# A change to a kernel

A Trainium2 kernel in raw Bass. Each change is traced through the code before it is run; then its result is given, and at the end why.

## The kernel

This version passes the check below. Lines that stand in the diff are not repeated here, as marked.

~~~python
from contextlib import ExitStack
# ... lines 2 to 8 stand in the diff
ACT = mybir.ActivationFunctionType
# ... lines 10 to 16 stand in the diff
    FEATS = NF + 1
    PAIRS = FEATS * NF // 2
    H1, H2 = w2.shape
    TILES = B // P
    BODY = 4
    BLOCKS = TILES // BODY
    assert D == P and w1.shape[0] == 2 * D + PAIRS and TILES == BODY * BLOCKS
    HOT = [f for f in range(NF) if tables[f].shape[0] == HOT_TABLE][-MAX_HOT:]
# ... lines 25 to 42 stand in the diff
    COLS = FEATS - 1
    Q = -(-COLS // PER_GROUP)
# ... lines 45 to 51 stand in the diff
        def ps(name, shape, dt=F32):
            return ctx.enter_context(nc.psum_tensor(name, shape, dt))
        def sem(name):
            return ctx.enter_context(nc.semaphore(name))
        idx = sb("idx", [P, TILES + 2, NF], I32)
        idx_slot = sb("idx_slot", [P, 2, NF], I32)
# ... lines 58 to 87 stand in the diff
        idx_pad_zero = sem("idx_pad_zero")
        gathered = [sem(f"gathered{s}") for s in range(2)]
        dense_landed = [sem(f"dense_landed{s}") for s in range(2)]
        w_landed = sem("w_landed")
        wd_landed = sem("wd_landed")
        bias_landed = sem("bias_landed")
        ones_set = sem("ones_set")
        ident_ready = sem("ident_ready")
        pads_zero = sem("pads_zero")
        wz_zero = sem("wz_zero")
        wd_summed = sem("wd_summed")
        turned = sem("turned")
        evac = [sem("evac_dve"), sem("evac_act")]
        gram_done = sem("gram_done")
        z_dve = sem("z_dve")
        z_act = sem("z_act")
        h_done = sem("h_done")
        h_ready = sem("h_ready")
        y_done = sem("y_done")
        y_copied = sem("y_copied")
# ... lines 108 to 115 stand in the diff
        hot_idx_turned = sem("hot_idx_turned")
        hot_idxT_ready = sem("hot_idxT_ready")
        pick_ready = sem("pick_ready")
# ... lines 119 to 126 stand in the diff
            out = []
            row = D
            for f in range(COLS):
                for j in range(PER_GROUP):
                    c0 = f + (j - f) % PER_GROUP
                    n = -(-(COLS - c0) // PER_GROUP)
                    if n <= 0:
                        continue
                    r0 = row + c0 - f
                    src = w1[r0:r0 + PER_GROUP * (n - 1) + 1:PER_GROUP, :]
                    part = ROWS * j + f
                    dst = wz[part:part + 1, c0 // PER_GROUP:c0 // PER_GROUP + n, :]
                    out.append((dst, src.rearrange("(o q) n -> o q n", o=1)))
                row += COLS - f
            return out
        LOADS = wz_loads()
        N_W = 16 * len(LOADS)
        @block.sync
        def _(sp):
            sp.dma_start(idx[:, 0:TILES, :], ids.rearrange("(p t) f -> p t f", t=TILES)).then_inc(idx_landed, 16)
# ... lines 147 to 165 stand in the diff
            sp.wait_ge(y_stored, 16)
        @block.gpsimd
        def _(pool):
            pool.memset(ones[:], 1.0).then_inc(ones_set, 1)
            pool.wait_ge(ones_set, 1)
            pool.affine_select(out=ident[:], in_=ones[:], compare_op=ALU.is_equal, fill=0.0, base=0,
                               pattern=[[-1, P]], channel_multiplier=1).then_inc(ident_ready, 1)
            pool.iota(row_of[:], [[1, HOT_ROWS]], base=0, channel_multiplier=HOT_ROWS,
                      allow_small_or_imprecise_dtypes=True).then_inc(rows_numbered, 1)
            with pool.Fori(0, TILES // 2) as u:
                for slot in range(2):
                    pool.wait_ge(idx_copied, 2 * u + slot + 1)
                    pool.sem_inc(slots_begun, 1)
                    for c, f in enumerate(COLD):
                        pool.indirect_dma_start(
# ... lines 181 to 256 stand in the diff
                    for tile in range(2):
                        for c in range(M2):
                            last = pe.matmul(h_ps[:, tile:tile + 1], h2[:, c, P * tile:P * (tile + 1)],
# ... lines 260 to 279 stand in the diff
                c = t // 4
                last = pe.transpose(g_ps[c // 2][0:NH, c % 2, P * (t % 4):P * (t % 4 + 1)], hot_idx[:, t, :],
                                    ident[:])
# ... lines 283 to 298 stand in the diff
            with pe.Fori(1, BLOCKS) as b:
                for slot in range(BODY):
                    step(b, slot)
            step(BLOCKS, 0, do_turn=False)
# ... lines 303 to 324 stand in the diff
                    last = copy(zz[ROWS * j:ROWS * (j + 1), s, :, :, 0:nq],
                                g[ROWS * s:ROWS * (s + 1), :, :, s, j:j + PER_GROUP * (nq - 1) + 1:PER_GROUP])
            last.then_inc(done, 1)
        @block.vector
        def _(dve):
            dve.memset(idx[:, TILES:, :], 0).then_inc(idx_pad_zero, 1)
            dve.wait_ge(idx_landed, 16)
            for slot in range(2):
                dve.tensor_copy(idx_slot[:, slot, :], idx[:, slot, :]).then_inc(idx_copied, 1)
            for h, f in enumerate(HOT):
                last = dve.tensor_copy(hot_idx[:, :, h], idx[:, 0:TILES, f])
# ... lines 336 to 454 stand in the diff
                    step(b, slot)
            step(BLOCKS, 0, do_turn=False)
            step(BLOCKS, 1, do_turn=False, prev=False)
def kernel(**inputs):
    import numpy as _np
    import concourse.bacc as _bacc
    from concourse import mybir as _mybir
    from concourse.bass_utils import run_bass_kernel_spmd as _run
    nc = _bacc.Bacc("TRN2", target_bir_lowering=False, num_devices=1)
    arrays, aps = {}, {}
    for name, value in inputs.items():
        a = _np.ascontiguousarray(value)
        arrays[f"in_{name}"] = a
        aps[name] = nc.dram_tensor(f"in_{name}", a.shape, _mybir.dt.from_np(a.dtype), kind="ExternalInput").ap()
    n_tables = aps["ids"].shape[1]
    y = nc.dram_tensor("out_y", (aps["ids"].shape[0], 1), _mybir.dt.float32, kind="ExternalOutput").ap()
    dlrm_tower(nc, aps["r_dense_features"], aps["ids"], [aps[f"tbl_{f}"] for f in range(n_tables)],
               aps["W_top1"], aps["b_top1"], aps["W_top2"], aps["b_top2"], aps["W_top3"], y)
    r = _run(nc, [arrays], core_ids=[0])
    return r.results[0]["out_y"]
~~~

## The check

Each version is built for the chip and then run in the instruction-level simulator with its race detector on. The run must end, and the outputs must be finite and agree with the reference within bounds. A version can fail by a data race, a semaphore race, a deadlock, NaN or inf, wrong values, a read of memory that it has not written, or a refusal by the build. The simulator fills memory that was never written with NaN and refuses most reads of bytes that still belong to an earlier tile.

## Change 1, to the kernel above

~~~diff
--- before.py
+++ after.py
@@ -2,7 +2,7 @@
 import concourse.bass as bass
 from concourse import mybir
 F32 = mybir.dt.float32
-BF16 = mybir.dt.bfloat16
+F32R = mybir.dt.float32r
 F16 = mybir.dt.float16
 I32 = mybir.dt.int32
 ALU = mybir.AluOpType
@@ -10,7 +10,7 @@
 P = 128
 HOT_TABLE = 1000
 HOT_ROWS = 8
-MAX_HOT = 5
+MAX_HOT = 6
 def dlrm_tower(nc, dense, ids, tables, w1, b1, w2, b2, w3, y):
     B, D = dense.shape
     NF = len(tables)
@@ -25,18 +25,16 @@
     COLD = [f for f in range(NF) if f not in HOT]
     NH, NC = len(HOT), len(COLD)
     HOT_P = HOT_TABLE // HOT_ROWS
-    PARTS = 3
+    HOT_AT_ONCE = 4
     ROWS = 32
     PER_GROUP = P // ROWS
-    TURNED = [0] + [f + 1 for f in COLD]
-    TRUNS = []
-    for at, f in enumerate(TURNED):
-        if TRUNS and len(TRUNS[-1]) < 4 and TRUNS[-1][-1][1] == f - 1:
-            TRUNS[-1].append((at, f))
-        else:
-            TRUNS.append([(at, f)])
-    TG = len(TRUNS)
-    PITCH = ROWS
+    RUN = 4
+    RUNS = [list(range(f, min(f + RUN, FEATS))) for f in range(0, FEATS, RUN)]
+    TG = len(RUNS)
+    SLOT_OF = {0: 0, **{f + 1: c + 1 for c, f in enumerate(COLD)}}
+    HOT_OF = {f + 1: h for h, f in enumerate(HOT)}
+    TC = sum(not all(f in HOT_OF for f in run) for run in RUNS)
+    assert all(f in HOT_OF for run in RUNS[TC:] for f in run)
     BANK_GROUPS = 4
     PIECES = P // (PER_GROUP * BANK_GROUPS)
     PAIRS_OF_BANKS = PIECES // 2
@@ -45,7 +43,8 @@
     UNIT = 2 * P
     M1, M2 = H1 // P, H2 // P
     HUSES = M1 + M2
-    assert TG <= PIECES and NH < PIECES and TG % 2 == 0 and PITCH >= FEATS
+    K1 = Q + 1
+    assert TG <= PIECES and 4 < NH <= 2 * HOT_AT_ONCE and ROWS >= FEATS
     with ExitStack() as ctx:
         def sb(name, shape, dt=F32):
             return ctx.enter_context(nc.sbuf_tensor(name, shape, dt))
@@ -58,30 +57,40 @@
         emb = sb("emb", [P, 2, NC + 1, D])
         ones = sb("ones", [P, P])
         ident = sb("ident", [P, P])
-        xT = sb("xT", [P, BODY * P * PITCH])
+        xT = sb("xT", [P, 2, P, ROWS])
         denseT = sb("denseT", [P, 2, UNIT])
-        z = sb("z", [P, 2, Q, UNIT])
-        wz = sb("wz", [P, Q, H1])
-        wd = sb("wd", [P, 2, H1])
-        w2s = sb("w2s", [P, M1, H2])
+        hot = sb("hot", [HOT_P, NH, 2, HOT_ROWS, D], F32R)
+        onehot = [sb(f"onehot{i}", [HOT_P, HOT_ROWS, P], F32R) for i in range(2)]
+        row_of = sb("row_of", [HOT_P, HOT_ROWS])
+        hot_idx = sb("hot_idx", [P, TILES, NH])
+        hot_idxT = sb("hot_idxT", [P, B], F16)
+        pick = sb("pick", [P, NH, P], F16)
+        with nc.sbuf_tensor("stage", [HOT_P, 2, HOT_ROWS * D], F32) as stage:
+            pass
+        z = sb("z", [P, Q, UNIT])
+        z_high = sb("z_high", [P, K1, UNIT], F32R)
+        z_low = sb("z_low", [P, K1, UNIT], F32R)
+        with nc.sbuf_tensor("wz", [P, K1, H1], F32) as wz:
+            pass
+        wz_low = sb("wz_low", [P, K1, H1], F32R)
+        wz_high = sb("wz_high", [P, K1, H1], F32R)
+        wd2 = sb("wd2", [P, H1])
+        with nc.sbuf_tensor("w2s", [P, M1, H2], F32) as w2s:
+            pass
+        w2_low = sb("w2_low", [P, M1, H2], F32R)
+        w2_high = sb("w2_high", [P, M1, H2], F32R)
         w3s = sb("w3s", [P, M2])
         b1s = sb("b1s", [P, M1])
         b2s = sb("b2s", [P, M2])
-        h1 = sb("h1", [P, M1, UNIT])
+        h1 = sb("h1", [P, 2, UNIT])
+        h1_high = sb("h1_high", [P, M1, UNIT], F32R)
+        h1_low = sb("h1_low", [P, M1, UNIT], F32R)
         h2 = sb("h2", [P, M2, UNIT])
         y_sb = sb("y_sb", [P, TILES])
-        hot = sb("hot", [HOT_P, NH, PARTS, HOT_ROWS, D], BF16)
-        onehot = [sb(f"onehot{i}", [HOT_P, HOT_ROWS, UNIT], BF16) for i in range(2)]
-        row_of = sb("row_of", [HOT_P, HOT_ROWS])
-        hot_idx = sb("hot_idx", [P, TILES, NH])
-        hot_idxT = sb("hot_idxT", [NH, B], F16)
-        pick = sb("pick", [NH, NH, P], F16)
-        hot_idx_all = sb("hot_idx_all", [P, NH, B], F16)
-        stage = [z[0:HOT_P, i, 0:HOT_ROWS * D // UNIT, :].rearrange("p a b -> p (a b)") for i in range(2)]
         t_ps = [ps(f"t_ps{i}", [P, 4, P]) for i in range(2)]
         g_ps = [ps(f"g_ps{i}", [P, 2, 512]) for i in range(2)]
         h_ps = ps("h_ps", [P, 512])
-        o_ps = ps("o_ps", [P, 512])
+        s_ps = ps("s_ps", [P, HOT_AT_ONCE, P])
         idx_landed = sem("idx_landed")
         idx_copied = sem("idx_copied")
         slots_begun = sem("slots_begun")
@@ -108,8 +117,6 @@
         y_stored = sem("y_stored")
         table_landed = [sem(f"table_landed{i}") for i in range(2)]
         high_cut = sem("high_cut")
-        rest_cut = sem("rest_cut")
-        mid_cut = sem("mid_cut")
         parts_cut = sem("parts_cut")
         rows_numbered = sem("rows_numbered")
         hot_idx_ready = sem("hot_idx_ready")
@@ -119,8 +126,14 @@
         spread = sem("spread")
         spread_kept = [sem("spread_kept_dve"), sem("spread_kept_act")]
         onehot_ready = sem("onehot_ready")
-        hot_done = sem("hot_done")
-        hot_kept = sem("hot_kept")
+        looked_up = sem("looked_up")
+        hot_idxT_zero = sem("hot_idxT_zero")
+        hot_spread = sem("hot_spread")
+        wz_high_cut = sem("wz_high_cut")
+        weights_cut = sem("weights_cut")
+        z_high_cut = sem("z_high_cut")
+        z_cut = sem("z_cut")
+        h_low_cut = sem("h_low_cut")
         block = ctx.enter_context(nc.Block())
         dense_tiles = dense.rearrange("(p t) d -> p t d", t=TILES)
         def wz_loads():
@@ -147,19 +160,27 @@
             def load_dense(t, slot):
                 sp.dma_start(emb[:, slot, 0, :], dense_tiles[:, bass.ds(t, 1), :].rearrange("p o d -> p (o d)")
                              ).then_inc(dense_landed[slot], 16)
+            def load_weights(n, of):
+                for dst, src in LOADS[n::of]:
+                    sp.dma_start(dst, src).then_inc(w_landed, 16)
             for slot in range(2):
                 load_dense(slot, slot)
             for h, f in enumerate(HOT):
                 if h >= 2:
                     sp.wait_ge(parts_cut, h - 1)
-                sp.dma_start(stage[h % 2], tables[f].rearrange("(p k) d -> p (k d)", k=HOT_ROWS)
+                sp.dma_start(stage[:, h % 2, :], tables[f].rearrange("(p k) d -> p (k d)", k=HOT_ROWS)
                              ).then_inc(table_landed[h % 2], 16)
-            sp.wait_ge(wz_zero, 1)
-            for dst, src in LOADS[::2]:
-                sp.dma_start(dst, src).then_inc(w_landed, 16)
-            with sp.Fori(1, TILES // 2) as u:
+                if h == 0:
+                    sp.wait_ge(wz_zero, 1)
+                if h < 5:
+                    load_weights(h, 7)
+            for slot in range(2):
+                sp.wait_ge(turned, TC * (slot + 1))
+                load_dense(2 + slot, slot)
+                load_weights(5 + slot, 7)
+            with sp.Fori(2, TILES // 2) as u:
                 for slot in range(2):
-                    sp.wait_ge(turned, TG * (2 * (u - 1) + slot + 1))
+                    sp.wait_ge(turned, TC * (2 * (u - 1) + slot + 1))
                     load_dense(2 * u + slot, slot)
             sp.wait_ge(y_copied, TILES // 2)
             sp.dma_start(y.rearrange("(p t) o -> p (t o)", t=TILES), y_sb[:]).then_inc(y_stored, 16)
@@ -181,76 +202,95 @@
                             emb[:, slot, c + 1, :], None, tables[f][:, :],
                             bass.IndirectOffsetOnAxis(ap=idx_slot[:, slot, f:f + 1], axis=0)
                         ).then_inc(gathered[slot], 16)
-        def features(slot):
-            return xT[:, slot * P * PITCH:(slot + 1) * P * PITCH].rearrange("d (s f) -> d s f", f=PITCH)
+        def groups_before(parity, b, slot):
+            return TG * BODY // 2 * b + (TG * slot + 1 - parity) // 2
         @block.tensor
         def _(pe):
-            def turn(b, slot, i):
+            def spread_hot(b, slot, c, first):
+                t = BODY * b + slot
+                if not (first and c == 0):
+                    pe.wait_ge(onehot_ready, NH * t + HOT_AT_ONCE * c)
+                for h in range(HOT_AT_ONCE * c, min(HOT_AT_ONCE * (c + 1), NH)):
+                    last = pe.matmul(s_ps[:, h % HOT_AT_ONCE, :], pick[:, h, :],
+                                     hot_idxT[:, bass.ds(P * t, P)], start=True, stop=True)
+                last.then_inc(hot_spread, 1)
+            def look_up(out, b, slot, h, first):
+                v = NH * (BODY * b + slot) + h
+                if first:
+                    pe.wait_ge(parts_cut, h + 1)
+                pe.wait_ge(onehot_ready, v + 1)
+                par = (NH * slot + h) % 2
+                for part in (1, 0):
+                    for k in range(HOT_ROWS):
+                        last = pe.matmul(out, hot[:, h, part, k, :], onehot[par][:, k, :],
+                                         start=(part == 1 and k == 0), stop=(part == 0 and k == HOT_ROWS - 1))
+                return last.then_inc(looked_up, 1)
+            def turn(b, slot, i, first):
                 k = TG * slot + i
                 if i == 0:
                     pe.wait_ge(dense_landed[slot % 2], 16 * (2 * b + slot // 2 + 1))
                     pe.wait_ge(gathered[slot % 2], 16 * NC * (2 * b + slot // 2 + 1))
                 if not (isinstance(b, int) and b == 0 and k < 2):
                     pe.wait_ge(evac[k % 2], TG * BODY // 2 * b + k // 2)
-                for n, (at, f) in enumerate(TRUNS[i]):
-                    last = pe.transpose(t_ps[k % 2][:, n, :], emb[:, slot % 2, at, :], ident[:])
-                last.then_inc(turned, 1)
+                for f in sorted(RUNS[i], key=lambda f: f not in HOT_OF):
+                    out = t_ps[k % 2][:, f - RUNS[i][0], :]
+                    if f in HOT_OF:
+                        h = HOT_OF[f]
+                        last = look_up(out, b, slot, h, first)
+                        if h == HOT_AT_ONCE - 2:
+                            spread_hot(b, slot, 1, first)
+                    else:
+                        last = pe.transpose(out, emb[:, slot % 2, SLOT_OF[f], :], ident[:])
+                if not all(f in HOT_OF for f in RUNS[i]):
+                    last.then_inc(turned, 1)
             def gram(b, slot, i, first):
                 m = PAIRS_OF_BANKS * slot + i // 2
                 if i == 0:
-                    pe.wait_ge(evac[0], TG // 2 * (BODY * b + slot + 1))
-                    pe.wait_ge(evac[1], TG // 2 * (BODY * b + slot + 1))
-                    pe.wait_ge(hot_kept, NH * (2 * b + slot // 2 + 1))
+                    for parity in range(2):
+                        pe.wait_ge(evac[parity], groups_before(parity, b, slot + 1))
                 if i % 2 == 0 and not (first and i < 4):
                     pe.wait_ge(z_dve, PAIRS_OF_BANKS * BODY * b + m - 1)
                     pe.wait_ge(z_act, PAIRS_OF_BANKS * BODY * b + m - 1)
-                x = features(slot)
+                x = xT[:, slot % 2]
+                w = PER_GROUP * COLS
                 for n in range(BANK_GROUPS):
                     s0 = PER_GROUP * (BANK_GROUPS * i + n)
-                    w = PER_GROUP * COLS
-                    last = pe.matmul(g_ps[m % 2][:, i % 2, n * w:(n + 1) * w], x[:, s0:s0 + PER_GROUP, :].rearrange("d s f -> d (s f)"),
+                    last = pe.matmul(g_ps[m % 2][:, i % 2, n * w:(n + 1) * w],
+                                     x[:, s0:s0 + PER_GROUP, :].rearrange("d s f -> d (s f)"),
                                      x[:, s0:s0 + PER_GROUP, 1:FEATS], start=True, stop=True)
                 if i % 2 == 1:
                     last.then_inc(gram_done, 1)
-            def look_up(b, half, h, first):
-                v = NH * (2 * b + half) + h
-                par = (NH * half + h) % 2
-                if first:
-                    pe.wait_ge(parts_cut, h + 1)
-                pe.wait_ge(onehot_ready, v + 1)
-                if not (first and h == 0):
-                    pe.wait_ge(hot_kept, v)
-                for part in range(PARTS):
-                    for k in range(HOT_ROWS):
-                        last = pe.matmul(o_ps[:, 0:UNIT], hot[:, h, part, k, :], onehot[par][:, k, :],
-                                         start=(part == 0 and k == 0),
-                                         stop=(part == PARTS - 1 and k == HOT_ROWS - 1))
-                last.then_inc(hot_done, 1)
+            def in_parts(out, w_high, w_low, x_high, x_low, start, stop):
+                pe.matmul(out, w_low, x_high, start=start, stop=False)
+                pe.matmul(out, w_high, x_low, start=False, stop=False)
+                return pe.matmul(out, w_high, x_high, start=False, stop=stop)
             def layers(b, half, i, first):
-                n0 = HUSES * (2 * b + half)
+                u = 2 * b + half
+                n0 = HUSES * u
                 out = h_ps[:, 0:UNIT]
                 if i < M1:
                     if i == 0:
                         if first:
-                            pe.wait_ge(w_landed, N_W)
-                            pe.wait_ge(wd_summed, 1)
+                            pe.wait_ge(weights_cut, 2)
                             pe.wait_ge(bias_landed, 64)
                         else:
-                            pe.wait_ge(y_copied, 2 * b + half)
-                        pe.wait_ge(z_dve, 2 * PAIRS_OF_BANKS * (2 * b + half + 1))
-                        pe.wait_ge(z_act, 2 * PAIRS_OF_BANKS * (2 * b + half + 1))
+                            pe.wait_ge(y_copied, u)
+                        pe.wait_ge(z_cut, u + 1)
                     if not (first and i == 0):
                         pe.wait_ge(h_ready, n0 + i)
-                    for q in range(Q):
-                        pe.matmul(out, wz[:, q, P * i:P * (i + 1)], z[:, half, q, :], start=(q == 0), stop=False)
-                    pe.matmul(out, wd[:, 0, P * i:P * (i + 1)], denseT[:, half, :], start=False,
-                              stop=True).then_inc(h_done, 1)
+                    cols = slice(P * i, P * (i + 1))
+                    for q in range(K1):
+                        last = in_parts(out, wz_high[:, q, cols], wz_low[:, q, cols], z_high[:, q, :],
+                                        z_low[:, q, :], q == 0, q == K1 - 1)
+                    last.then_inc(h_done, 1)
                 elif i < M1 + M2:
-                    c = i - M1
+                    cols = slice(P * (i - M1), P * (i - M1 + 1))
                     pe.wait_ge(h_ready, n0 + i)
+                    if i == M1:
+                        pe.wait_ge(h_low_cut, M1 * (u + 1))
                     for k in range(M1):
-                        last = pe.matmul(out, w2s[:, k, P * c:P * (c + 1)], h1[:, k, :],
-                                         start=(k == 0), stop=(k == M1 - 1))
+                        last = in_parts(out, w2_high[:, k, cols], w2_low[:, k, cols], h1_high[:, k, :],
+                                        h1_low[:, k, :], k == 0, k == M1 - 1)
                     last.then_inc(h_done, 1)
                 elif i == PIECES - 1:
                     pe.wait_ge(h_ready, n0 + HUSES)
@@ -260,20 +300,21 @@
                                              w3s[:, c:c + 1], start=(c == 0), stop=(c == M2 - 1))
                     last.then_inc(y_done, 1)
             def step(b, slot, do_turn=True, prev=True, unit=True):
+                first = isinstance(b, int) and b == 0
+                if do_turn:
+                    spread_hot(b, slot, 0, first and slot == 0)
                 for i in range(PIECES):
                     if do_turn and i < TG:
-                        turn(b, slot, i)
+                        turn(b, slot, i, first and slot == 0)
                     if prev:
                         if slot:
-                            gram(b, slot - 1, i, isinstance(b, int) and b == 0 and slot == 1)
+                            gram(b, slot - 1, i, first and slot == 1)
                         else:
                             gram(b - 1, BODY - 1, i, False)
-                    if do_turn and slot % 2 == 0 and 1 <= i <= NH:
-                        look_up(b, slot // 2, i - 1, isinstance(b, int) and b == 0 and slot == 0)
                     if unit and slot == 1:
                         layers(b - 1, 1, i, False)
                     if unit and slot == 3:
-                        layers(b, 0, i, isinstance(b, int) and b == 0)
+                        layers(b, 0, i, first)
             pe.wait_ge(ident_ready, 1)
             pe.wait_ge(hot_idx_ready, 1)
             for t in range(TILES):
@@ -283,16 +324,8 @@
             last.then_inc(hot_idx_turned, 1)
             pe.wait_ge(hot_idxT_ready, 1)
             pe.wait_ge(pick_ready, 1)
-            for h in range(NH):
-                for c in range(4):
-                    if h:
-                        pe.wait_ge(spread_kept[c % 2], 2 * (h - 1) + c // 2 + 1)
-                    pe.matmul(g_ps[c // 2][:, c % 2, :], pick[:, h, :], hot_idxT[:, 512 * c:512 * (c + 1)],
-                              start=True, stop=True).then_inc(spread, 1)
             step(0, 0, prev=False)
             pe.wait_ge(pads_zero, 1)
-            pe.wait_ge(spread_kept[0], 2 * NH)
-            pe.wait_ge(spread_kept[1], 2 * NH)
             step(0, 1, unit=False)
             step(0, 2)
             step(0, 3)
@@ -303,22 +336,25 @@
             step(BLOCKS, 1, do_turn=False, prev=False)
         def copy_turned(engine, b, slot, i, copy):
             k = TG * slot + i
-            engine.wait_ge(turned, TG * BODY * b + k + 1)
-            n, f0 = len(TRUNS[i]), TRUNS[i][0][1]
+            if RUNS[i][0] in HOT_OF and all(f in HOT_OF for f in RUNS[i]):
+                engine.wait_ge(looked_up, NH * (BODY * b + slot) + HOT_OF[RUNS[i][-1]] + 1)
+            else:
+                engine.wait_ge(turned, TC * (BODY * b + slot) + i + 1)
+            n, f0 = len(RUNS[i]), RUNS[i][0]
             if i == 0:
                 half, tile = slot // 2, slot % 2
                 copy(denseT[:, half, P * tile:P * (tile + 1)], t_ps[k % 2][:, 0, :])
-            copy(features(slot)[:, :, f0:f0 + n].rearrange("d s f -> d f s"),
+            copy(xT[:, slot % 2, :, f0:f0 + n].rearrange("d s f -> d f s"),
                  t_ps[k % 2][:, 0:n, :]).then_inc(evac[k % 2], 1)
         def copy_pairs(engine, b, slot, i, copy, members, done):
             m = PAIRS_OF_BANKS * slot + i // 2
-            half, tile = slot // 2, slot % 2
+            tile = slot % 2
             engine.wait_ge(gram_done, PAIRS_OF_BANKS * BODY * b + m + 1)
             w = PER_GROUP * COLS
             g = g_ps[m % 2][:, :, 0:BANK_GROUPS * w].rearrange("r e (n s c) -> r e n s c", n=BANK_GROUPS, s=PER_GROUP)
             size = 2 * PER_GROUP * BANK_GROUPS
             s0 = P * tile + size * (i // 2)
-            zz = z[:, half, :, s0:s0 + size].rearrange("r q (e n s) -> r s e n q", e=2, s=PER_GROUP)
+            zz = z[:, :, s0:s0 + size].rearrange("r q (e n s) -> r s e n q", e=2, s=PER_GROUP)
             for s in members:
                 for j in range(PER_GROUP):
                     nq = -(-(COLS - j) // PER_GROUP)
@@ -336,119 +372,144 @@
             last.then_inc(hot_idx_ready, 1)
             dve.wait_ge(ident_ready, 1)
             for h in range(NH):
-                last = dve.tensor_copy(pick[:, h, :], ident[0:NH, h:h + 1].to_broadcast([NH, P]))
+                last = dve.tensor_copy(pick[:, h, :], ident[:, h:h + 1].to_broadcast([P, P]))
             last.then_inc(pick_ready, 1)
+            dve.memset(hot_idxT[:], 0.0).then_inc(hot_idxT_zero, 1)
             dve.memset(wz[:], 0.0).then_inc(wz_zero, 1)
             for h in range(NH):
                 part = hot[:, h].rearrange("p a k d -> p a (k d)")
                 dve.wait_ge(high_cut, h + 1)
-                dve.tensor_tensor(stage[h % 2], stage[h % 2], part[:, 0, :], ALU.subtract).then_inc(rest_cut, 1)
-                dve.wait_ge(mid_cut, h + 1)
-                dve.tensor_tensor(part[:, 2, :], stage[h % 2], part[:, 1, :], ALU.subtract).then_inc(parts_cut, 1)
-                for c in (0, 2):
-                    dve.wait_ge(spread, 4 * h + c + 1)
-                    dve.tensor_copy(hot_idx_all[:, h, 512 * c:512 * (c + 1)],
-                                    g_ps[c // 2][:, c % 2, :]).then_inc(spread_kept[0], 1)
+                dve.tensor_tensor(part[:, 1, :], stage[:, h % 2, :], part[:, 0, :].bitcast(F32),
+                                  ALU.subtract).then_inc(parts_cut, 1)
             dve.wait_ge(idx_pad_zero, 1)
-            for slot in range(BODY):
-                dve.memset(features(slot)[:, :, FEATS:PITCH], 0.0)
+            dve.memset(xT[:, :, :, FEATS:ROWS], 0.0)
             dve.wait_ge(parts_cut, NH)
-            dve.memset(z[2 * ROWS:P, :, Q - 1, :], 0.0).then_inc(pads_zero, 1)
-            def one_hot(b, half, h, first):
-                v = NH * (2 * b + half) + h
-                par = (NH * half + h) % 2
-                if first and h == 0:
-                    dve.wait_ge(spread_kept[0], 2 * NH)
-                    dve.wait_ge(spread_kept[1], 2 * NH)
-                    dve.wait_ge(rows_numbered, 1)
+            dve.memset(z[2 * ROWS:P, Q - 1, :], 0.0).then_inc(pads_zero, 1)
+            dve.wait_ge(rows_numbered, 1)
+            def one_hot(b, slot, h, first):
+                v = NH * (BODY * b + slot) + h
+                dve.wait_ge(hot_spread, 2 * (BODY * b + slot) + h // HOT_AT_ONCE + 1)
                 if not (first and h < 2):
-                    dve.wait_ge(hot_done, v - 1)
-                here = hot_idx_all[0:HOT_P, h, bass.ds(UNIT * (2 * b + half), UNIT)]
-                for k in range(HOT_ROWS):
-                    last = dve.tensor_scalar(onehot[par][:, k, :], here, row_of[:, k:k + 1], None, ALU.is_equal)
-                last.then_inc(onehot_ready, 1)
-            def step(b, slot, do_turn=True, prev=True):
+                    dve.wait_ge(looked_up, v - 1)
+                here = s_ps[0:HOT_P, h % HOT_AT_ONCE, :].unsqueeze(1).to_broadcast([HOT_P, HOT_ROWS, P])
+                rows = row_of[:].unsqueeze(2).to_broadcast([HOT_P, HOT_ROWS, P])
+                dve.tensor_tensor(onehot[(NH * slot + h) % 2][:], here, rows, ALU.is_equal).then_inc(onehot_ready, 1)
+            def step(b, slot, do_turn=True, prev=True, unit=True):
+                first = isinstance(b, int) and b == 0 and slot == 0
+                if unit and slot % 2:
+                    cut_z(2 * b - (slot == 1), int(slot == 1))
                 for i in range(PIECES):
-                    if do_turn and slot % 2 == 0 and i < NH:
-                        one_hot(b, slot // 2, i, isinstance(b, int) and b == 0 and slot == 0)
-                    if do_turn and i < TG and i % 2 == 0:
-                        copy_turned(dve, b, slot, i, dve.tensor_copy)
+                    if do_turn and i == 0:
+                        for h in range(2):
+                            one_hot(b, slot, h, first)
+                    if do_turn and i < TG:
+                        for f in RUNS[i]:
+                            if f in HOT_OF and HOT_OF[f] + 2 < NH:
+                                one_hot(b, slot, HOT_OF[f] + 2, first)
+                        if (TG * slot + i) % 2 == 0:
+                            copy_turned(dve, b, slot, i, dve.tensor_copy)
                     if prev and i % 2 == 1:
                         bb, ss = (b, slot - 1) if slot else (b - 1, BODY - 1)
                         copy_pairs(dve, bb, ss, i, dve.tensor_copy, (0, 1), z_dve)
                     if do_turn and i == TG - 1:
-                        dve.wait_ge(turned, TG * (BODY * b + slot + 1))
+                        dve.wait_ge(turned, TC * (BODY * b + slot + 1))
                         dve.tensor_copy(idx_slot[:, slot % 2, :], idx[:, bass.ds(BODY * b + slot + 2, 1), :]
                                         .rearrange("p o f -> p (o f)")).then_inc(idx_copied, 1)
-            step(0, 0, prev=False)
+                    if unit and slot % 2 and i < M1:
+                        u = 2 * b - (slot == 1)
+                        dve.wait_ge(h_ready, HUSES * u + i + 1)
+                        dve.tensor_tensor(h1_low[:, i, :], h1[:, i % 2, :], h1_high[:, i, :].bitcast(F32),
+                                          ALU.subtract).then_inc(h_low_cut, 1)
+            def cut_z(u, half):
+                dve.wait_ge(z_high_cut, u + 1)
+                dve.tensor_tensor(z_low[:, 0:Q, :], z[:], z_high[:, 0:Q, :].bitcast(F32), ALU.subtract)
+                dve.tensor_tensor(z_low[:, Q, :], denseT[:, half, :], z_high[:, Q, :].bitcast(F32),
+                                  ALU.subtract).then_inc(z_cut, 1)
+            step(0, 0, prev=False, unit=False)
+            step(0, 1, unit=False)
             dve.wait_ge(wd_landed, 32)
-            dve.tensor_tensor(wd[:, 0, :], wd[:, 0, :], wd[:, 1, :], ALU.add).then_inc(wd_summed, 1)
-            for slot in range(1, BODY):
-                step(0, slot)
+            dve.tensor_tensor(wz[:, Q, :], wz[:, Q, :], wd2[:], ALU.add).then_inc(wd_summed, 1)
+            step(0, 2)
+            dve.wait_ge(wz_high_cut, 2)
+            dve.tensor_tensor(wz_low[:], wz[:], wz_high[:].bitcast(F32), ALU.subtract).then_inc(weights_cut, 1)
+            dve.tensor_tensor(w2_low[:], w2s[:], w2_high[:].bitcast(F32), ALU.subtract).then_inc(weights_cut, 1)
+            step(0, 3)
             with dve.Fori(1, BLOCKS) as b:
                 for slot in range(BODY):
                     step(b, slot)
             step(BLOCKS, 0, do_turn=False)
+            step(BLOCKS, 1, do_turn=False, prev=False)
         @block.scalar
         def _(act):
-            act.dma_start(wd[:, 0, :], w1[0:D, :]).then_inc(wd_landed, 16)
-            act.dma_start(wd[:, 1, :], w1[D + PAIRS:2 * D + PAIRS, :]).then_inc(wd_landed, 16)
             act.dma_start(w2s[:], w2.rearrange("(m p) n -> p m n", p=P)).then_inc(bias_landed, 16)
             with nc.allow_non_contiguous_dma(reason="a few hundred words, once"):
                 act.dma_start(b1s[:], b1.rearrange("(m p) -> p m", p=P)).then_inc(bias_landed, 16)
                 act.dma_start(b2s[:], b2.rearrange("(m p) -> p m", p=P)).then_inc(bias_landed, 16)
                 act.dma_start(w3s[:], w3.rearrange("(m p) o -> p (m o)", p=P)).then_inc(bias_landed, 16)
+            act.dma_start(wd2[:], w1[D + PAIRS:2 * D + PAIRS, :]).then_inc(wd_landed, 16)
+            act.wait_ge(wz_zero, 1)
+            act.dma_start(wz[:, Q, :], w1[0:D, :]).then_inc(wd_landed, 16)
+            act.wait_ge(hot_idxT_zero, 1)
             act.wait_ge(hot_idx_turned, 1)
             for c in range(4):
-                last = act.copy(hot_idxT[:, 512 * c:512 * (c + 1)], g_ps[c // 2][0:NH, c % 2, :])
+                last = act.copy(hot_idxT[0:NH, 512 * c:512 * (c + 1)], g_ps[c // 2][0:NH, c % 2, :])
             last.then_inc(hot_idxT_ready, 1)
             for h in range(NH):
-                part = hot[:, h].rearrange("p a k d -> p a (k d)")
                 act.wait_ge(table_landed[h % 2], 16 * (h // 2 + 1))
-                act.copy(part[:, 0, :], stage[h % 2]).then_inc(high_cut, 1)
-                act.wait_ge(rest_cut, h + 1)
-                act.copy(part[:, 1, :], stage[h % 2]).then_inc(mid_cut, 1)
-                for c in (1, 3):
-                    act.wait_ge(spread, 4 * h + c + 1)
-                    act.copy(hot_idx_all[:, h, 512 * c:512 * (c + 1)],
-                             g_ps[c // 2][:, c % 2, :]).then_inc(spread_kept[1], 1)
-            act.wait_ge(wz_zero, 1)
-            for dst, src in LOADS[1::2]:
-                act.dma_start(dst, src).then_inc(w_landed, 16)
-            def keep_hot(b, half, h):
-                act.wait_ge(hot_done, NH * (2 * b + half) + h + 1)
-                for tile in range(2):
-                    last = act.copy(features(2 * half + tile)[:, :, HOT[h] + 1], o_ps[:, P * tile:P * (tile + 1)])
-                last.then_inc(hot_kept, 1)
+                act.copy(hot[:, h, 0].rearrange("p k d -> p (k d)"), stage[:, h % 2, :]).then_inc(high_cut, 1)
+            def cut_z(b, half, first):
+                u = 2 * b + half
+                if not first:
+                    act.wait_ge(h_done, HUSES * (u - 1) + M1)
+                act.wait_ge(z_dve, 2 * PAIRS_OF_BANKS * (u + 1))
+                act.wait_ge(z_act, 2 * PAIRS_OF_BANKS * (u + 1))
+                act.copy(z_high[:, 0:Q, :], z[:])
+                act.copy(z_high[:, Q, :], denseT[:, half, :]).then_inc(z_high_cut, 1)
             def layers(b, half, i, first):
-                n0 = HUSES * (2 * b + half)
+                u = 2 * b + half
                 if i < HUSES:
                     if first and i == 0:
                         act.wait_ge(bias_landed, 64)
-                    act.wait_ge(h_done, n0 + i + 1)
-                    dst, bias = (h1[:, i, :], b1s[:, i:i + 1]) if i < M1 else (h2[:, i - M1, :],
-                                                                              b2s[:, i - M1:i - M1 + 1])
-                    act.activation(dst, h_ps[:, 0:UNIT], ACT.Relu, bias=bias).then_inc(h_ready, 1)
+                    act.wait_ge(h_done, HUSES * u + i + 1)
+                    if i < M1:
+                        if not (first and i < 2):
+                            act.wait_ge(h_low_cut, M1 * u + i - 1)
+                        act.activation(h1_high[:, i, :], h_ps[:, 0:UNIT], ACT.Relu, bias=b1s[:, i:i + 1])
+                        act.activation(h1[:, i % 2, :], h_ps[:, 0:UNIT], ACT.Relu,
+                                       bias=b1s[:, i:i + 1]).then_inc(h_ready, 1)
+                    else:
+                        act.activation(h2[:, i - M1, :], h_ps[:, 0:UNIT], ACT.Relu,
+                                       bias=b2s[:, i - M1:i - M1 + 1]).then_inc(h_ready, 1)
                 elif i == PIECES - 1:
-                    act.wait_ge(y_done, 2 * b + half + 1)
+                    act.wait_ge(y_done, u + 1)
                     act.copy(y_sb[:, bass.ds(BODY * b + 2 * half, 2)], h_ps[:, 0:2]).then_inc(y_copied, 1)
             def step(b, slot, do_turn=True, prev=True, unit=True):
+                first = isinstance(b, int) and b == 0
+                if unit and slot == 1:
+                    cut_z(b - 1, 1, False)
+                if unit and slot == 3:
+                    cut_z(b, 0, first)
                 for i in range(PIECES):
-                    if do_turn and i < TG and i % 2 == 1:
+                    if do_turn and i < TG and (TG * slot + i) % 2 == 1:
                         copy_turned(act, b, slot, i, act.copy)
                     if prev and i % 2 == 1:
+                        if unit and slot % 2 and i == 1:
+                            act.wait_ge(z_cut, 2 * b - (slot == 1) + 1)
                         bb, ss = (b, slot - 1) if slot else (b - 1, BODY - 1)
                         copy_pairs(act, bb, ss, i, act.copy, (2, 3), z_act)
-                    if do_turn and slot % 2 == 0 and 1 <= i <= NH:
-                        keep_hot(b, slot // 2, i - 1)
                     if unit and slot == 1:
                         layers(b - 1, 1, i, False)
                     if unit and slot == 3:
-                        layers(b, 0, i, isinstance(b, int) and b == 0)
+                        layers(b, 0, i, first)
             step(0, 0, prev=False)
             act.wait_ge(parts_cut, NH)
             step(0, 1, unit=False)
             step(0, 2)
+            act.wait_ge(w_landed, N_W)
+            act.wait_ge(wd_summed, 1)
+            act.copy(wz_high[:], wz[:]).then_inc(wz_high_cut, 1)
+            act.wait_ge(bias_landed, 64)
+            act.copy(w2_high[:], w2s[:]).then_inc(wz_high_cut, 1)
             step(0, 3)
             with act.Fori(1, BLOCKS) as b:
                 for slot in range(BODY):
~~~

### Trace

1. The diff, in order.
- Constants: BF16 becomes F32R; MAX_HOT 5→6; PARTS gives way to HOT_AT_ONCE=4; RUNS, TC, SLOT_OF, HOT_OF and K1=Q+1 are new; TG may be odd.
- SBUF: xT has 2 tile buffers and z has one; z_high/low, wz_high/low, w2_high/low and h1_high/low are F32R; stage, wz and w2s are allocated and freed at once.
- PSUM: o_ps is replaced by s_ps.
- Semaphores: looked_up, hot_spread, hot_idxT_zero, wz_high_cut, weights_cut, z_high_cut, z_cut and h_low_cut are added; rest_cut, mid_cut, hot_done and hot_kept go.
- SP: weight loads are interleaved with table loads. PE: look-ups write into t_ps; layers use three products.
- DVE/ACT: odd-TG parity, cut_z, weight cuts, h1_low.

2. Sizes. The table count is not printed; NF=26 fits the old pads (Q=7, pad rows from 64) and is used here. Four 512 chunks give B=2048, TILES=16, BLOCKS=4. COLS=26, PIECES=8. With the last six tables hot, HOT_OF maps 21..26 to 0..5. RUNS are 0-3, …, 20-23, 24-26, so TG=7 and TC=6. The assert on `RUNS[TC:]` holds. With M1=4 and M2=2, HUSES=6 fits below piece 7. The real shapes are left out.

3. PSUM: t_ps 2 banks, g_ps 4, h_ps 1, s_ps 4·128·4=2048 bytes, one. Eight in all. A gram bank uses 4·104=416 words. SBUF with H1=512, H2=256: hot 49152, xT 32768, wz pair 32768, emb 21504, z with its two parts 23552, the w2 pair 8192, onehot 8192, h1 with its parts 10240, and about 15.5 KB of the rest. That is near 202 KB against about 212,800 usable bytes, more than 5 KiB of margin.

4. Do the freed buffers get overwritten too early? stage is 8192 bytes; z is 7168, so stage also covers 1024 bytes of z_high. z is first written by the DVE pad memset, after `dve.wait_ge(parts_cut, NH)`, and by ACT in step(0,1), after its own `act.wait_ge(parts_cut, NH)`. z_high is written later still. wz and wz_low have the same size and base, so `wz_low = wz - wz_high` is elementwise in place. ACT's read of wz ends before `wz_high_cut`. The same holds for w2s and w2_low. Closed.

5. Weights. SP waits wz_zero at h=0, then issues LOADS residues 0-4, and 5, 6 after turned reaches 6 and 12. All seven residues sum to N_W. ACT loads wz row Q after wz_zero, and wd2; DVE adds after `wd_landed, 32`. ACT copies after w_landed N_W and wd_summed. DVE reaches its wait on wz_high_cut only after step(0,2), the step ACT must also finish. No cycle.

6. Hot index spread. hot_idxT has 128 rows; who writes rows NH and up? The DVE memset, before ACT's copy through `hot_idxT_zero`. pick comes from all of ident, so rows other than h are zero. Values below 1000 are exact in F16. s_ps reuse: c=1 writes places 0,1 after `onehot_ready >= 6t+4`, when h=0..3 have been read; c=0 of the next tile waits 6(t+1). No bank conflict between PE and DVE.

7. One-hot and look-up by hand, tile t. DVE does h=0,1 at i=0. At i=5 PE runs look-up 0, 1, 2 (hot sorted first). DVE one_hot(2) needs looked_up 6t+1, one_hot(3) 6t+2. PE then waits 6t+4 and spreads c=1; one_hot(4) needs hot_spread 2t+2 and looked_up 6t+3. PE transposes f=20 and increments turned. At i=6 look-up 3 runs, one_hot(5) needs 6t+4, and look-ups 4, 5 follow. Each buffer of v was last read by look-up v-2, count v-1. The chain advances; tile 1 starts at v=6 with wait 5, and tile 15 has v=90..95 with the same form.

8. Could look-up `start=True` in a bank with other finished columns harm them? The Trainium skill's PSUM page says first_mm clears bits, not data, over the bank and written quadrants. Every 16-matmul group ends before another group in that t_ps bank starts, and the spread between look-ups 2 and 3 goes to s_ps. Data survives.

9. Odd TG. k=7·slot+i, and evac gains 14 per body on each parity. groups_before(0,b,1)=14b+4 and (1,b,1)=14b+3: groups 0,2,4,6 and 1,3,5. For slot 3 the wait is 14b+14 on both. turn waits 14b+k//2, which is group k-2. The all-hot run 6 does not increment turned; copy_turned waits looked_up 6t+6 there. turned is thus 6 per tile, matching SP, idx_slot and copies 0..5.

10. xT in two buffers: the copies of tile t overwrite tile t-2, whose gram PE issued in step t-1, before the turn whose turned the copy awaits. The TensorE page of the Trainium skill has matmuls complete in program order. Closed. Pads are set before step(0,1) by pads_zero.

11. z with one buffer. Unit 0 (tiles 0,1) is gathered by the end of step 2. At step 3 ACT waits z_dve and z_act 8, copies z_high, and DVE writes z_low. Does a copy of tile 2's pairs come too soon? ACT waits `z_cut` at i==1. DVE's write awaits gram_done, which PE increments in piece 1 after layers 0 passed z_cut. Ordered. Overwriting z_high for unit 1 waits h_done 6·0+4, the last layer-1 read; the final unit is 7, cut in step(BLOCKS,1), which DVE now also has.

12. denseT: slot 0 goes to DVE (k=0), slot 1 to ACT (k=7), slot 2 DVE, slot 3 ACT. The cuts read half 0 at slot 3 and half 1 at slot 1. The next ACT write follows its z_cut wait; DVE's follows its own cut and PE's turned. Its readiness is covered by evac, then gram, then z_dve/z_act.

13. h1 has two buffers: ACT at i waits h_low_cut 4u+i-1, so i=2 of unit 0 waits 1. DVE cuts i after h_ready 6u+i+1. PE needs h_low_cut 4(u+1) at piece 4; DVE supplies the fourth in piece 3, before its i=5 waits on PE. For unit 0, pieces 0..3 run without a circle. h_ready rides on the second activation, so h_ps is free then.

14. Operands: one_hot reads one PSUM and one SBUF input, which the VectorE rules permit; both sides of every F32R matmul are F32R; two-SBUF-input subtractions start at partition 0. Each F32R part is written by an ACT or DVE instruction under that dtype. Is precision enough? hot keeps two parts where bf16 had three, and a wider mantissa covers this; the Trainium skill does not state fp32r's width. Low times low is dropped, a second-order term.

15. No fault was found. The riskiest new access is DVE and ACT overwriting the single z while the cuts read it; ACT's `act.wait_ge(z_cut, ...)` and PE's `pe.wait_ge(z_cut, u + 1)` ahead of gram_done close it. What remains open is the unseen shapes and the builder's view of F32R. The forecast is a pass.

Verdict before the run: it passes the check (chance of passing: 83 in 100).

### Result

The version passed the check.

## Why change 1 passed

A near version deadlocked:

~~~text
DeadlockException: Deadlock detected!
simulate(): machine quiescent with 44 timeline(s) still parked — deadlock:
  core 0 I-2776: parked on SemWait { wait: SyncWait { sync_type: semaphore, id: 145, ant_name: Some("z_high_cut"), wait_mode: sem_ge_imm, wait_value: Some(2), wait_reg: None }, receive_overhead_ns: 7 }
  core 0 I-286: parked on SemWait { wait: SyncWait { sync_type: semaphore, id: 101, ant_name: Some("idx_copied"), wait_mode: sem_ge_reg, wait_value: None, wait_reg: Some("Pool_tmp_283") }, receive_overhead_ns: 8 }
[cut]
~~~

From that version to this one:

~~~diff
--- before.py
+++ after.py
@@ -398,5 +398,5 @@
                 first = isinstance(b, int) and b == 0 and slot == 0
                 if unit and slot % 2:
-                    cut_z(2 * b + slot // 2 - (slot == 1), int(slot == 1))
+                    cut_z(2 * b - (slot == 1), int(slot == 1))
                 for i in range(PIECES):
                     if do_turn and i == 0:
@@ -417,5 +417,5 @@
                                         .rearrange("p o f -> p (o f)")).then_inc(idx_copied, 1)
                     if unit and slot % 2 and i < M1:
-                        u = 2 * b + slot // 2 - (slot == 1)
+                        u = 2 * b - (slot == 1)
                         dve.wait_ge(h_ready, HUSES * u + i + 1)
                         dve.tensor_tensor(h1_low[:, i, :], h1[:, i % 2, :], h1_high[:, i, :].bitcast(F32),
@@ -495,5 +495,5 @@
                     if prev and i % 2 == 1:
                         if unit and slot % 2 and i == 1:
-                            act.wait_ge(z_cut, 2 * b + slot // 2 - (slot == 1) + 1)
+                            act.wait_ge(z_cut, 2 * b - (slot == 1) + 1)
                         bb, ss = (b, slot - 1) if slot else (b - 1, BODY - 1)
                         copy_pairs(act, bb, ss, i, act.copy, (2, 3), z_act)
~~~

The most delicate point is the unit number, which DVE, ACT and PE each form separately around the single `z`. At slot 1 the unit being cut is `2 * (b - 1) + 1`, or 2b-1. At slot 3 it is 2b. `2 * b - (slot == 1)` gives both, matching ACT's `u = 2 * b + half` in `cut_z` and PE's `z_cut, u + 1`.

In `step(0, 3)` ACT raises `z_high_cut` to 1. DVE waits for 1, cuts the low part and raises `z_cut` to 1, which frees PE's layers and ACT's `i == 1` wait.

The near version added `slot // 2`, which is 0 at slot 1 but 1 at slot 3. In `step(0, 3)` DVE therefore waited for `z_high_cut` 2, exactly the message's `wait_value: Some(2)`. The second increment comes only from ACT's unit 1 cut at slot 1 of the next body. ACT cannot get there: in piece 0 its `layers` waits for `h_done` 1 from PE, whose own `layers` waits for `z_cut` 1, which only DVE raises. Pool's parked wait on `idx_copied` is likely a consequence of DVE having stopped.

The deciding rule comes from the code: a wait may ask only for increments its producer can make before the waiter gets past that wait. The same cycle of waits would hang a chip (not run).

The trace in hindsight. The forecast was right. Step 11 came nearest, with `z_dve` and `z_act` at 8, `h_done` at 4 and the `z_cut` wait. Step 11 never worked out DVE's `2 * b - (slot == 1)` or ACT's `z_cut` target at slots 1 and 3, and step 13 left `u` unevaluated on the DVE side, so the expression that broke the near version went unchecked. Steps 2 and 3 rested on guessed shapes. The pass settles the doubts of step 15 for the check: the build accepted the real shapes and the F32R operands, and the values stayed within bounds.

To carry over. When several engines each compute a unit number for a shared counter, evaluate every engine's expression at each slot that uses it, in the first body and a later one, and compare it with the increments made by then.
